# A change to a kernel

A Trainium2 kernel in raw Bass. Each change is traced through the code before it is run; then its result is given, and at the end why.

## The inputs

From the reference program:

~~~python
kernel_name = 'mk_vit_tower_d2_tok_img256_r4_d0c51f'
~~~

The reference program's inputs, by name, type and shape:

~~~text
x: float32 [64, 64, 64, 3]
L0_tok_fc0_w: float32 [3, 64]
L0_tok_fc0_b: float32 [64]
L0_tok_w1r: float32 [4, 64, 64, 16, 16]
L0_tok_w1i: float32 [4, 64, 64, 16, 16]
L0_tok_w2r: float32 [4, 64, 64, 16, 16]
L0_tok_w2i: float32 [4, 64, 64, 16, 16]
L0_tok_pw_w: float32 [4, 64, 64]
L0_tok_pw_b: float32 [4, 64]
L0_tok_gamma: float32 [4, 64]
L0_tok_beta: float32 [4, 64]
L0_tok_fc1_w: float32 [64, 128]
L0_tok_fc1_b: float32 [128]
L0_tok_fc2_w: float32 [128, 1]
L0_tok_fc2_b: float32 [1]
L0_attn_t: float32 [4]
L0_attn_w_qkv: float32 [64, 384]
L0_attn_mem_kv: float32 [2, 4, 32, 4]
L0_attn_w_out: float32 [128, 64]
L0_attn_b_out: float32 [64]
L0_attn_g_out: float32 [64]
L0_attn_g_pre: float32 [64]
L0_ffn_Wg: float32 [8, 64]
L0_ffn_bg: float32 [8]
L0_ffn_W1: float32 [8, 256, 64]
L0_ffn_b1: float32 [8, 256]
L0_ffn_W2: float32 [8, 64, 256]
L0_ffn_b2: float32 [8, 64]
L1_attn_Wq: float32 [64, 64]
L1_attn_bq: float32 [64]
L1_attn_Wk: float32 [64, 64]
L1_attn_bk: float32 [64]
L1_attn_Wv: float32 [64, 64]
L1_attn_bv: float32 [64]
L1_attn_Wo: float32 [64, 64]
L1_attn_bo: float32 [64]
L1_ffn_gate_w: float32 [64, 16]
L1_ffn_gate_b: float32 [16]
L1_ffn_w1: float32 [16, 64, 128]
L1_ffn_b1: float32 [16, 128]
L1_ffn_w2: float32 [16, 128, 64]
L1_ffn_b2: float32 [16, 64]
L1_ffn_gamma: float32 [64]
L1_ffn_beta: float32 [64]
~~~

## The kernel

This version passes the check below. Parts that the changes do not touch are left out, as marked.

~~~python
from contextlib import ExitStack
import numpy as np
import concourse.bass as bass
from concourse import mybir
F32 = mybir.dt.float32
F16 = mybir.dt.float16
ACT = mybir.ActivationFunctionType
ALU = mybir.AluOpType
AX = mybir.AxisListType
P = 128
C = 64
S = 64
# ... lines 13 to 19 left out
Q = 4
GI = 2 * Q
BK = 512
EPS = 1e-5
ENGINES = 5
def dft_constants():
# ... lines 26 to 35 left out
    g0 = np.stack([np.kron(np.eye(2), np.cos(h_ang)), np.kron(np.eye(2), -np.sin(h_ang))], 1)
    cs, sn = np.cos(w_ang), np.sin(w_ang)
    part = np.stack([np.stack([cs, -sn], 1), np.stack([sn, cs], 1)], 0)
# ... lines 39 to 50 left out
def tower_layout(x, fc0_w, fc0_b, w1r, w1i, w2r, w2i, pw_w):
    x, fc0_w, fc0_b, pw_w, w1r, w1i, w2r, w2i = (
        np.asarray(t) for t in (x, fc0_w, fc0_b, pw_w, w1r, w1i, w2r, w2i))
    B = x.shape[0]
# ... lines 55 to 72 left out
def build(nc, d, B, out):
# ... lines 74 to 76 left out
    with ExitStack() as ctx:
        def sem(name):
            return ctx.enter_context(nc.semaphore(name))
# ... lines 80 to 84 left out
        ident = sb("ident", [P, P])
# ... lines 86 to 107 left out
        def at(off, *shape, parts=P):
            n = int(np.prod(shape))
            assert off + n <= ARENA, (off, shape)
            v = arena[0:parts, off:off + n]
            if len(shape) == 2:
                v = v.rearrange("p (a b) -> p a b", a=shape[0])
            if len(shape) == 3:
                v = v.rearrange("p (a b c) -> p a b c", a=shape[0], b=shape[1])
            if len(shape) == 4:
                v = v.rearrange("p (a b c e) -> p a b c e", a=shape[0], b=shape[1], c=shape[2])
            return v
        banks = ctx.enter_context(nc.psum_tensor("bank", [P, 8, BK], F32))
        bank = [banks[:, i, :] for i in range(8)]
        phase_done = sem("phase_done")
        zeroed = sem("zeroed")
        waited = {e.engine: sem(f"waited_{n}") for n, e in (
# ... lines 124 to 140 left out
        g0 = at(1024 + B * K1 + M2 * P + 384, P)
        spec0 = [at(8192 + u * NCH * MB * MC, NCH, MB, 2, K1) for u in range(2)]
        assert 1024 + B * K1 + M2 * P + 512 <= 8192
        def sync_spectrum0(sp):
# ... lines 145 to 153 left out
            for u in range(2):
                half_p = slice(u * C, (u + 1) * C)
# ... lines 156 to 168 left out
        def tensor_spectrum0(pe):
# ... lines 170 to 174 left out
            with pe.Fori(0, NP // 2) as i:
                for u in range(2):
# ... lines 177 to 184 left out
                    for k in range(4):
                        part, wh = k // 2, k % 2
# ... lines 187 to 197 left out
        def vector_spectrum0(dve):
# ... lines 199 to 203 left out
            for u in range(2):
                half_p = slice(u * C, (u + 1) * C)
# ... lines 206 to 214 left out
            with dve.Fori(0, NB // 2 if NB > 1 else 1) as t:
                for u in range(2 if NB > 1 else 1):
                    for k in range(M2):
# ... lines 218 to 220 left out
                        dve.tensor_copy(spec0[u][:, k // 2, :, k % 2, :],
                                        bank[4 + k % 4][:].rearrange("p (b k) -> p b k", b=MB)).then_inc(fc0_copied, 1)
# ... lines 223 to 248 left out
        def sync_mix(sp, l, first):
            def load(c):
                u = c % 3
                if c > 2:
                    sp.wait_ge(mix_done, (l * NCH + c) * 2 - 4)
                sp.dma_start(s_sb[u][:, 0], spec_in[c]).then_inc(s_loaded[u], 16)
                sp.dma_start(w_sb[u], d["w_modes"][l, c]).then_inc(w_loaded[u], 16)
            def store(c):
                for v in range(2):
                    sp.wait_ge(mixed_turned, (l * NCH + c) * 8 + (4 * v + 12))
                    sp.dma_start(spec_out[2 * c + v], m_sb[c % 2][v].rearrange("p b o -> p (b o)")).then_inc(mixed_stored[c % 2], 16)
            for c in range(3):
                load(c)
            for u in range(2):
                half_p = slice(u * C, (u + 1) * C)
                for dst, name in ((gamma, "gamma"), (beta, "beta")):
                    sp.dma_start(dst[half_p, :], d[name][l].rearrange("(c a) -> c a", a=1)).then_inc(layer_loaded, 16)
                if not first:
                    sp.dma_start(wst[half_p, :], d["pw_t"][l]).then_inc(layer_loaded, 16)
                    sp.dma_start(pwb[half_p, :], d["pw_b"][l].rearrange("(c a) -> c a", a=1)).then_inc(layer_loaded, 16)
# ... lines 269 to 273 left out
            sp.sem_inc(waited[sp.engine], 1)
            for u in range(2):
                sp.wait_ge(mixed_stored[u], l * (NCH * 16) + (NCH * 16 + 32))
            sp.sem_inc(waited[sp.engine], 1)
        def tensor_mix(pe, l, first):
            for c in range(NCH):
# ... lines 280 to 284 left out
                for v in range(2):
                    pe.wait_ge(mixed_turned, n * 8 + (4 * v + 4))
                    pe.sem_inc(waited[pe.engine], 1)
# ... lines 288 to 294 left out
        def scalar_mix(act, l, first):
# ... lines 296 to 298 left out
            for c in range(NCH):
                u = c % 3
                act.wait_ge(s_loaded[u], third(l, c))
                act.activation(s_sb[u][0:C, 1], s_sb[u][C:P, 0], ACT.Copy).then_inc(imag_up, 1)
        def vector_mix(dve, l, first):
            if first:
                dve.sem_inc(mixed_turned, 8)
            def rotate(c):
                u = c % 3
                dve.wait_ge(s_loaded[u], third(l, c))
                dve.sem_inc(waited[dve.engine], 1)
                dve.tensor_copy(s_sb[u][C:P, 1], s_sb[u][0:C, 0]).then_inc(real_down, 1)
                dve.wait_ge(imag_up, l * NCH + (c + 1))
                dve.tensor_scalar(s_sb[u][C:P, 0], s_sb[u][C:P, 0], -1.0, None, ALU.mult).then_inc(imag_negated, 1)
# ... lines 313 to 347 left out
        def sync_inverse(sp, l, first):
# ... lines 349 to 354 left out
            def load_group(g, i):
# ... lines 356 to 358 left out
                sp.dma_start(grp[g % 2][:, k2].rearrange("p m b o -> p m (b o)"),
                             spec_out[k2, :, g * (GI * HB):(g + 1) * (GI * HB)].rearrange("m p x -> p m x")).then_inc(grp_loaded[g % 2], 16)
# ... lines 361 to 382 left out
        def fill_basis(eng, u):
            for par in range(2):
                eng.tensor_copy(hin[u][par][FREQ[par]].rearrange("p (h r x) -> p h r x", h=2, r=RP),
                                hpx(fb2[FREQ[par], :]).unsqueeze(2).to_broadcast([C, 2, RP, S])).then_inc(filled[u], 1)
        def gpsimd_inverse(pool, l, first):
            for par in range(2):
                pool.tensor_copy(a2[1][par][CHAN[par]], wst[CHAN[par], :].unsqueeze(2).to_broadcast([C, C, RP])).then_inc(filled[1], 1)
        def tensor_inverse(pe, l, first):
            if first:
                pe.sem_inc(y_done, 8)
            def rows(p):
# ... lines 394 to 397 left out
                pe.sem_inc(waited[pe.engine], 1)
                for r in range(2):
                    for v in range(2):
                        for par in range(2):
                            k_p = slice(v * C, (v + 1) * C)
                            mm = pe.matmul(bank[2 * v + r][FREQ[par], :], ga[k_p, r * S:(r + 1) * S],
                                           grp[p // Q % 2][k_p, :, par * Q + q, :], start=True, stop=True,
                                           tile_position=(v * C, (1 - par) * C))
# ... lines 406 to 409 left out
            def columns(p, T):
# ... lines 411 to 420 left out
                pe.sem_inc(waited[pe.engine], 1)
# ... lines 422 to 436 left out
            pe.matmul(bank[0][:, 0:1], half[:], bn[:, 0:1], start=True, stop=True).then_inc(bn_sum, 1)
            pe.wait_ge(bn_step, l * BN_STEPS + 4)
            pe.matmul(bank[1][:, 0:1], half[:], bn[:, 4:5], start=True, stop=True).then_inc(bn_sum, 1)
        BN_STEPS = 8
        def scalar_inverse(act, l, first):
# ... lines 442 to 444 left out
            def gelu(s):
# ... lines 446 to 449 left out
                if par == 0:
                    act.wait_ge(in_loaded[v], l * (NP * 16) + (p * 16 + 16))
                    act.sem_inc(waited[act.engine], 1)
# ... lines 453 to 466 left out
            for par in range(2):
                act.activation(a2[0][par][CHAN[par]], wst[CHAN[par], :].unsqueeze(2).to_broadcast([C, C, RP]),
                               ACT.Copy).then_inc(filled[0], 1)
# ... lines 470 to 478 left out
            act.sem_inc(waited[act.engine], 1)
            act.activation(bn[:, 6:7], bn[:, 5:6], ACT.Sqrt).then_inc(bn_root, 1)
        def vector_inverse(dve, l, first):
# ... lines 482 to 484 left out
            def turn(p, i):
                n = l * NP + p
                v, half_c, par = i // 4, i // 2 % 2, i % 2
                if i == 0:
                    dve.wait_ge(rows_done, n + 1)
                    dve.wait_ge(y_done, n * 4 + 4)
                c0 = half_c * 16
                dve.transpose(a2[p % 2][par][FREQ[par], v * 32 + c0:v * 32 + c0 + 16, :],
                              banks[FREQ[par], 2 * v:2 * v + 2, :].rearrange("p r (k c) -> p c r k", k=M2)[:, c0:c0 + 16]
                              ).then_inc(rows_turned, 1)
            def moments(p, t):
# ... lines 496 to 498 left out
                dve.bn_stats(stats[:, p * 48 + 6 * t:p * 48 + 6 * t + 6],
                             by_half(yout[p % 2])[:, T // 2, h, T % 2 * BK:T % 2 * BK + BK]).then_inc(y_seen, 1)
# ... lines 501 to 514 left out
            base = l * BN_STEPS
            dve.wait_ge(y_seen, (l + 1) * (NP * 8) + 16)
            dve.sem_inc(waited[dve.engine], 1)
            dve.bn_aggr(bn[:, 0:2], stats[:]).then_inc(bn_step, 1)
            dve.wait_ge(bn_step, base + 1)
            dve.tensor_copy(bn[:, 2:3], bn[:, 0:1]).then_inc(bn_step, 1)
            dve.wait_ge(bn_sum, l * 2 + 1)
            dve.tensor_tensor(bn[:, 3:4], bn[:, 0:1], bank[0][:, 0:1], ALU.subtract).then_inc(bn_step, 1)
            dve.wait_ge(bn_step, base + 3)
            dve.scalar_tensor_tensor(out=bn[:, 4:5], in0=bn[:, 3:4], scalar=bn[:, 3:4], in1=bn[:, 1:2],
                                     op0=ALU.mult, op1=ALU.add).then_inc(bn_step, 1)
            dve.wait_ge(bn_sum, l * 2 + 2)
            dve.tensor_scalar(bn[:, 5:6], bank[1][:, 0:1], EPS, None, ALU.add).then_inc(bn_step, 1)
            dve.wait_ge(bn_root, l + 1)
            dve.reciprocal(bn[:, 7:8], bn[:, 6:7]).then_inc(bn_step, 1)
            dve.wait_ge(bn_step, base + 6)
            dve.tensor_tensor(scale[:], bn[:, 7:8], gamma[:], ALU.mult).then_inc(bn_step, 1)
            dve.wait_ge(bn_step, base + 7)
            dve.tensor_tensor(bn[:, 8:9], scale[:], bank[0][:, 0:1], ALU.mult).then_inc(bn_step, 1)
            dve.wait_ge(bn_step, base + 8)
            dve.tensor_tensor(shift[:], beta[:], bn[:, 8:9], ALU.subtract).then_inc(stat_taken, 1)
            dve.wait_ge(stat_taken, l + 1)
            dve.sem_inc(waited[dve.engine], 1)
# ... lines 538 to 543 left out
        FO = Q * PX
# ... lines 545 to 549 left out
        def sync_forward(sp, lf):
            def load(F, g, q):
                sp.wait_ge(px_turned, (F * Q + q) * 4 + 4)
                sp.dma_start(hf[q], y_dram[g * Q + q]).then_inc(f_loaded[q], 16)
            def store(F, g):
                sp.wait_ge(hdft_turned, F * (2 * Q) + (2 * Q + 2))
                sp.dma_start(spec_in[:, :, g * GI:(g + 1) * GI, :].rearrange("h p b m -> p h (b m)"),
                             xs[g % 2].rearrange("p h b m k -> p h (b m k)")).then_inc(spec_stored[g % 2], 16)
# ... lines 558 to 566 left out
            sp.sem_inc(waited[sp.engine], 1)
        def tensor_forward(pe, lf):
            def w_dft(n, q):
                pe.wait_ge(px_turned, n * 4 + (4 * Q + 4))
                pe.wait_ge(wdft_turned, n * 2 + 2)
                pe.sem_inc(waited[pe.engine], 1)
# ... lines 573 to 580 left out
            def h_dft(n, q):
                pe.wait_ge(wdft_turned, n * 2 + 4)
                pe.wait_ge(hdft_turned, n * 2 + 2)
                pe.sem_inc(waited[pe.engine], 1)
# ... lines 585 to 611 left out
        def vector_forward(dve, lf):
            def px_turn(p, v):
                dve.wait_ge(f_ready, lf * (NP * 4) + (p * 4 + v + 1))
                row = v % 2 * 32 + v // 2 * 16
                dve.transpose(hT[p % 2][:, :, row:row + 16, :].rearrange("p s h c -> p h s c"),
                              hf[p % Q][:, v * 2 * BK:(v + 1) * 2 * BK].rearrange("p (h s x) -> p h s x", h=16, s=2)).then_inc(px_turned, 1)
# ... lines 618 to 646 left out
        HO = FO
# ... lines 648 to 650 left out
        HO += 64
        tokb = [at(HO + u * BK, BK) for u in range(2)]
        RG = GI * 8
        TB = 8
        STEPS = Q * TB
        LAG = 3
        def sync_head(sp):
            for g in range(NG):
                for q in range(Q):
# ... lines 660 to 665 stand in the diff
                g, q, t = n // STEPS, n // TB % Q, n % TB
                pe.wait_ge(e_ready, (g * Q + q) * 2 + t // 4 + 1)
                if n >= NB_F:
                    pe.wait_ge(fc1_gelu, n - NB_F + 1)
                for par in range(2):
                    half_p = slice(par * C, (par + 1) * C)
                    mm = pe.matmul(bank[2 * (n % NB_F) + par], fc1[half_p, :], hf[q][half_p, t * BK:(t + 1) * BK],
                                   start=True, stop=True)
                mm.then_inc(fc1_done, 1)
            def second(n):
# ... lines 676 to 679 left out
                for j in range(4):
                    par, t2 = j // 2, j % 2
                    row = w // 4 * 4 + w % 2 * 2 + w // 2 % 2
                    mm = pe.matmul(bank[6 + g % 2][32 * j:32 * j + 32, :], win[:, 31 - row:63 - row],
                                   gb[(n + t2) % NB_G][:, par * BK:(par + 1) * BK], start=(w == 0), stop=(w == 15),
                                   tile_position=(0, 32 * j))
# ... lines 686 to 711 left out
        def vector_head(dve):
# ... lines 713 to 715 left out
            for g in range(NG):
# ... lines 717 to 719 left out
                dve.tensor_scalar(tokb[g % 2], bank[6 + g % 2], fc2b[:], None, ALU.add).then_inc(tok_ready, 1)
# ... lines 721 to 727 left out
                pool.wait_ge(tok_stored[u], NG // 2 * 64)
        tok = nc.dram_tensor("tok", [B * S, S], F32, kind="Internal").ap().rearrange("(a r) x -> a (r x)", r=GI)
        NT = B * S // P
        TG = NT // 4
        HD, HEADS, MEM = 32, 4, 4
        HID = HEADS * HD
        E0, E1 = 8, 16
        h_tok = at(0, NT, C)
# ... lines 736 to 742 stand in the diff
        gpre_b = at(TO, C); TO += C
        gout_b = at(TO, C); TO += C
        bout_b = at(TO, C); TO += C
        memk = at(TO, MEM); TO += MEM
# ... lines 747 to 753 stand in the diff
        w2 = [at(TO, 16, C), at(TO + 16 * C, 16, C)]; TO += 32 * C
        b2 = [at(TO, C, parts=E0), at(TO + C, C, parts=E1)]; TO += 2 * C
        wqT, wkT, wvT, woT = (at(TO + i * C, C, parts=C) for i in range(4)); TO += 4 * C
        wqk0 = at(TO, 2, parts=C); TO += 2
        bqk0_b = at(TO, 2); TO += 2
        bq_c, bk_c = at(TO, 1, parts=C), at(TO + 1, 1, parts=C); TO += 2
        bv_b, bo_b, gamma_b, beta_b = (at(TO + i * C, C) for i in range(4)); TO += 4 * C
# ... lines 761 to 772 stand in the diff
            return v.unsqueeze(2).to_broadcast([P, NT, C])
# ... lines 774 to 782 stand in the diff
            load(gout_b, row("g_out").to_broadcast([P, C]))
            load(bout_b, row("b_out").to_broadcast([P, C]))
            load(memk, d["mem_k"])
            for u in range(4):
                load(vmem[u // 2][u % 2], d["mem_v"].unsqueeze(1).to_broadcast([MEM, GI // 2, HID]))
# ... lines 788 to 795 stand in the diff
                load(w2[m], d[f"w2_{m}"])
                load(b2[m], d[f"b2_{m}"])
            for dst, name in ((wqT, "wq_t"), (wkT, "wk_t"), (wvT, "wv_t"), (woT, "wo_t")):
                load(dst, d[name])
            load(wqk0, d["wqk0"])
            load(fold_y, d["c_fold"])
            load(bqk0_b, row("bqk0").to_broadcast([P, 2]))
            load(bq_c, d["bq"].rearrange("(c a) -> c a", a=1))
# ... lines 804 to 810 stand in the diff
            dve.tensor_reduce(red[:, 0, :], src, AX.X, ALU.add).then_inc(ln_step, 1)
            dve.wait_ge(ln_step, base + LN["sum"])
            dve.tensor_scalar(red[:, 1, :], red[:, 0, :], -1.0 / C, None, ALU.mult).then_inc(ln_step, 1)
            dve.wait_ge(ln_step, base + LN["mean"])
            dve.tensor_tensor(dst, src, over_c(red[:, 1, :]), ALU.add).then_inc(ln_step, 1)
            dve.wait_ge(ln_step, base + LN["centre"])
            dve.tensor_tensor(sq, dst, dst, ALU.mult).then_inc(ln_step, 1)
            dve.wait_ge(ln_step, base + LN["square"])
            dve.tensor_reduce(red[:, 2, :], sq, AX.X, ALU.add).then_inc(ln_step, 1)
            dve.wait_ge(ln_step, base + LN["sumsq"])
            dve.tensor_scalar(red[:, 3, :], red[:, 2, :], 1.0 / C, EPS, ALU.mult, ALU.add).then_inc(ln_step, 1)
            dve.wait_ge(ln_step, base + LN["root"])
            dve.reciprocal(red[:, 5, :], red[:, 4, :]).then_inc(ln_step, 1)
            dve.wait_ge(ln_step, base + LN["inverse"])
            dve.tensor_tensor(dst, dst, over_c(red[:, 5, :]), ALU.mult).then_inc(ln_step, 1)
            dve.wait_ge(ln_step, base + LN["scale"])
        def scalar_norm(act, k):
            act.wait_ge(ln_step, k * NLN + LN["var"])
            act.activation(red[:, 4, :], red[:, 3, :], ACT.Sqrt).then_inc(ln_step, 1)
        RMS, NRMS = steps("square", "sumsq", "root", "floor", "inverse", "scale")
        def vector_rms(dve, k, src):
            base = k * NRMS
            dve.tensor_tensor(sq, src, src, ALU.mult).then_inc(rms_step, 1)
            dve.wait_ge(rms_step, base + RMS["square"])
            dve.tensor_reduce(red[:, 2, :], sq, AX.X, ALU.add).then_inc(rms_step, 1)
            dve.wait_ge(rms_step, base + RMS["root"])
            dve.tensor_scalar(red[:, 5, :], red[:, 4, :], 1e-12, None, ALU.max).then_inc(rms_step, 1)
            dve.wait_ge(rms_step, base + RMS["floor"])
            dve.reciprocal(red[:, 6, :], red[:, 5, :]).then_inc(rms_step, 1)
            dve.wait_ge(rms_step, base + RMS["inverse"])
            dve.tensor_scalar(red[:, 7, :], red[:, 6, :], float(C) ** 0.5, None, ALU.mult).then_inc(rms_step, 1)
            dve.wait_ge(rms_step, base + RMS["scale"])
        def scalar_rms(act, k):
            act.wait_ge(rms_step, k * NRMS + RMS["sumsq"])
            act.activation(red[:, 4, :], red[:, 2, :], ACT.Sqrt).then_inc(rms_step, 1)
        A, NA = steps("xr", "xn", "turn", "xT", "proj", "k_max", "k_top", "k_sub", "k_exp", "k_sum", "k_inv", "kT", "kT_copy",
                      "ctx", "ctx_scale", "ctx_mask", "q_max", "q_sub", "q_exp", "q_sum", "q_inv", "q_scale", "q_norm",
                      "qT", "qT_copy", "att", "att_copy", "out", "out_bias")
        lane_bank = (bank[0:4], bank[4:8])
        next_free = [work]
        def lanes(*shape, parts=P):
# ... lines 852 to 858 stand in the diff
        kTs = lanes(GI, HID, parts=C + MEM)
        ctx_s = lanes(GI, HID)
        qs = lanes(4, HID)
        qst = lanes(4, 16)
        qT = lanes(BK)
        attT = lanes(BK)
        SCALE = HD ** -0.5
        def tensor_attention(pe):
            with pe.Fori(0, TG // 2) as r:
                def at_(u, s):
                    pe.wait_ge(attn_step[u], r * NA + A[s])
                    pe.sem_inc(waited[pe.engine], 1)
# ... lines 871 to 910 left out
        def scalar_attention(act):
            with act.Fori(0, TG // 2) as r:
                at_ = lambda u, s: act.wait_ge(attn_step[u], r * NA + A[s])
                for u in range(2):
                    at_(u, "turn")
                    act.activation(xTs[u], lane_bank[u][0][0:C, :], ACT.Copy).then_inc(attn_step[u], 1)
# ... lines 917 to 923 left out
                    c.then_inc(attn_step[u], 1)
                for u in range(2):
                    at_(u, "q_sub")
                    act.activation(qs[u], qs[u], ACT.Exp).then_inc(attn_step[u], 1)
                for u in range(2):
                    at_(u, "qT")
                    act.activation(qT[u], lane_bank[u][1][:], ACT.Copy).then_inc(attn_step[u], 1)
                for u in range(2):
# ... lines 932 to 938 stand in the diff
            vector_norm(dve, 0, h_tok, x_tok)
            vector_rms(dve, 0, x_tok)
            with dve.Fori(0, TG // 2) as r:
                at_ = lambda u, s: dve.wait_ge(attn_step[u], r * NA + A[s])
                then = lambda u, ins: ins.then_inc(attn_step[u], 1)
                k_of = lambda u: lane_bank[u][1][:].rearrange("p (b n) -> p b n", b=GI)
                q_of = lambda u: lane_bank[u][2][:].rearrange("p (a e) -> p a e", e=HD)
                qs_of = lambda u: qs[u].rearrange("p t (a e) -> p (t a) e", e=HD)
# ... lines 947 to 1003 left out
            for u in range(2):
                dve.wait_ge(attn_step[u], TG // 2 * NA + 1)
            vector_rms(dve, 1, o_tok)
            for i, (a, b) in enumerate(((o_tok, over_c(red[:, 7, :])), (o_tok, row4(gout_b, NT)))):
                dve.tensor_tensor(a, a, b, ALU.mult).then_inc(attn_end, 1)
                dve.wait_ge(attn_end, i + 1)
            dve.tensor_tensor(o_tok, o_tok, x_tok, ALU.add).then_inc(attn_end, 1)
            dve.wait_ge(attn_end, 3)
            dve.tensor_tensor(h_tok, h_tok, o_tok, ALU.add).then_inc(attn_end, 1)
# ... lines 1013 to 1067 stand in the diff
            def pick(s, one, i, n):
                then(dve.tensor_reduce(tp[:, i, :], s, AX.X, ALU.max))
                at_("m" + n)
                then(dve.tensor_tensor(one, s, e(tp[:, i, :]), ALU.is_equal))
                at_("eq" + n)
                then(dve.tensor_tensor(w, one, rk, ALU.mult))
                at_("rk" + n)
                then(dve.tensor_reduce(tp[:, 2, :], w, AX.X, ALU.max))
# ... lines 1076 to 1081 stand in the diff
            then(dve.tensor_tensor(lo, sc, w, ALU.mult))
            at_("rest")
            then(dve.scalar_tensor_tensor(out=lo, in0=o1, scalar=-3.0e38, in1=lo, op0=ALU.mult, op1=ALU.add))
            at_("low")
            pick(lo, o2, 1, "2")
            then(dve.tensor_tensor(tp[:, 3, :], tp[:, 1, :], tp[:, 0, :], ALU.subtract))
            at_("p")
            then(dve.tensor_scalar(tp[:, 5, :], tp[:, 4, :], 1.0, None, ALU.add))
            at_("p1")
            then(dve.reciprocal(tp[:, 6, :], tp[:, 5, :]))
            at_("r1")
            then(dve.tensor_tensor(tp[:, 7, :], tp[:, 4, :], tp[:, 6, :], ALU.mult))
            at_("r2")
            then(dve.tensor_tensor(w, o1, e(tp[:, 6, :]), ALU.mult))
            at_("c1")
# ... lines 1097 to 1103 stand in the diff
        ST = 8
        NST = TG * ST
        PAIRS = (4, 8)
        AHEAD = 2
        def pair_of(m, i):
            return m * TG * PAIRS[0] + i // HT[m]
# ... lines 1110 to 1117 stand in the diff
        def tensor_experts(pe, m):
# ... lines 1119 to 1139 stand in the diff
                if i % ST == 0 and g0 + G > 1:
                    pe.wait_ge(ysum_copied, g0 + G - 1)
                pe.wait_ge(relu_done[n % 2], n // 2 + 1)
                for a in range(2):
                    mm = pe.matmul(bank[6 + G % 2][a * C:(a + 1) * C, :], w2[m][:, (i % ST // H * 2 + a) * H + i % H, :],
                                   hid[n % 4][:, a * BK:(a + 1) * BK], start=(i % ST == 0), stop=(a == 1 and i % ST == ST - 1),
# ... lines 1146 to 1201 stand in the diff
                    act.wait_ge(hid_done, n + 1)
# ... lines 1203 to 1211 stand in the diff
        def vector_experts(dve, m):
# ... lines 1213 to 1244 stand in the diff
                    dve.wait_ge(hid_done, n + 1)
                    if n >= 4:
                        dve.wait_ge(ex_used, n - 3)
# ... lines 1248 to 1255 stand in the diff
        next_free[0] = work
        qT1, kT1 = lanes(BK, parts=C), lanes(BK, parts=C)
        v1 = lanes(GI, C, parts=C)
        zt = lanes(4, 2)
        mk = lanes(4)
        pr = lanes(4, C)
        ps_ = lanes(4, 4)
        pT = lanes(BK, parts=C)
        oT = lanes(BK, parts=C)
        ob = lanes(4, C)
        def tensor_self(pe):
            with pe.Fori(0, TG // 2) as r:
                def at_(u, s):
                    pe.wait_ge(self_step[u], r * NF + F[s])
                    pe.sem_inc(waited[pe.engine], 1)
# ... lines 1271 to 1306 left out
        def scalar_self(act):
            with act.Fori(0, TG // 2) as r:
                at_ = lambda u, s: act.wait_ge(self_step[u], r * NF + F[s])
                for u in range(2):
                    at_(u, "turn")
                    act.activation(xTs[u], lane_bank[u][0][0:C, :], ACT.Copy).then_inc(self_step[u], 1)
# ... lines 1313 to 1318 left out
                for u in range(2):
                    at_(u, "pT")
                    act.activation(pT[u], lane_bank[u][2][0:C, :], ACT.Copy).then_inc(self_step[u], 1)
                for u in range(2):
                    at_(u, "att")
                    act.activation(oT[u], lane_bank[u][3][0:C, :], ACT.Copy).then_inc(self_step[u], 1)
        def vector_self(dve):
            with dve.Fori(0, TG // 2) as r:
# ... lines 1327 to 1365 left out
                for u in range(2):
                    at_(u, "out")
                    then(u, dve.tensor_tensor(ob[u], lane_bank[u][0][:, 0:4 * C].rearrange("p (t c) -> p t c", t=4), row4(bo_b), ALU.add))
                for u in range(2):
                    at_(u, "bias")
                    hg = h_tok[:, bass.ds(r * 8 + 4 * u, 4), :]
                    then(u, dve.tensor_tensor(hg, hg, ob[u], ALU.add))
            for u in range(2):
                dve.wait_ge(self_step[u], TG // 2 * NF + 1)
# ... lines 1375 to 1393 stand in the diff
            scalar_rms(act, 1)
            for m in range(2):
                if m == 1:
                    scalar_norm(act, 2)
                    scalar_self(act)
# ... lines 1399 to 1408 stand in the diff
                if m == 1:
# ... lines 1410 to 1417 stand in the diff
                if m == 0:
                    dve.tensor_tensor(h_tok, h_tok, o_tok, ALU.add).then_inc(fin_step, 1)
                    dve.wait_ge(fin_step, 1)
            dve.tensor_scalar(x_tok[:, :, C - 1], x63, 1.0, None, ALU.mult).then_inc(ones_set, 1)
            dve.wait_ge(ones_set, 4)
            dve.tensor_tensor(x_tok, x_tok, o_tok, ALU.add).then_inc(fin_step, 1)
            dve.wait_ge(fin_step, 2)
            vector_norm(dve, 4, x_tok, o_tok)
            dve.tensor_tensor(o_tok, o_tok, row4(gamma_b, NT), ALU.mult).then_inc(fin_step, 1)
            dve.wait_ge(fin_step, 3)
            dve.tensor_tensor(o_tok, o_tok, row4(beta_b, NT), ALU.add).then_inc(fin_step, 1)
            dve.wait_ge(fin_step, 4)
            dve.tensor_tensor(h_tok, h_tok, o_tok, ALU.add).then_inc(fin_step, 2)
# ... lines 1431 to 1524 left out
def pair_layout(w, b):
    E, _, H = w.shape
# ... lines 1527 to 1529 left out
def kernel(x, **inputs):
# ... lines 1531 to 1549 left out
    E, H, _ = W1.shape
# ... lines 1551 to 1567 left out
    B = x.shape[0]
# ... lines 1569 to 1572 left out
~~~

## The check

Each version is built for the chip and then run in the instruction-level simulator with its race detector on. The run must end, and the outputs must be finite and agree with the reference within bounds. A version can fail by a data race, a semaphore race, a deadlock, NaN or inf, wrong values, a read of memory that it has not written, or a refusal by the build. The simulator fills memory that was never written with NaN and refuses most reads of bytes that still belong to an earlier tile.

## Change 1, to the kernel above

~~~diff
--- before.py
+++ after.py
@@ -660,6 +660,8 @@
                     if g > 0:
                         sp.wait_ge(fc1_done, (g - 1) * STEPS + q * TB + TB)
                     sp.dma_start(hf[q], y_dram[g * Q + q]).then_inc(e_loaded[q], 16)
+                if g == 1:
+                    sync_load_weights(sp)
         def tensor_head(pe):
             pe.wait_ge(fc2_ready, 2)
             def first(n):
@@ -736,7 +738,8 @@
         x_tok = at(NT * C, NT, C)
         o_tok = at(2 * NT * C, NT, C)
         sq = at(3 * NT * C, NT, C)
-        TO = 4 * NT * C
+        work = 4 * NT * C
+        TO = HO + 2 * BK
         red = at(TO, 8, NT); TO += 8 * NT
         wqkv = at(TO, 3 * HID, parts=C); TO += 3 * HID
         w_out = at(TO, C); TO += C
@@ -747,7 +750,7 @@
         memk_max = at(TO, 4); TO += 4
         headmask = at(TO, HID); TO += HID
         wg = [at(TO, E0, parts=C), at(TO + E0, E1, parts=C)]; TO += E0 + E1
-        bg_b = [at(TO, E0), at(TO + E0, E1)]; TO += E0 + E1
+        wg63 = [at(TO, E0, parts=C), at(TO + E0, E1, parts=C)]; TO += E0 + E1
         w1 = [at(TO, 8, P), at(TO + 8 * P, 8, P)]; TO += 2 * 8 * P
         w63 = [at(TO, 8, P), at(TO + 8 * P, 8, P)]; TO += 2 * 8 * P
         fold_y = at(TO, C); TO += C
@@ -761,12 +764,11 @@
         rank = at(TO, E1); TO += E1
         xgs = [at(TO + u * 4 * C, 4, C) for u in range(2)]; TO += 8 * C
         xTs = [at(TO + u * BK, BK, parts=C) for u in range(2)]; TO += 2 * BK
-        xg, xT = xgs[0], xTs[0]
-        work = TO
-        tok_loaded, ln_step, rms_step = sem("tok_loaded"), sem("ln_step"), sem("rms_step")
+        upper = TO
+        tok_loaded, tail_loaded, ln_step, rms_step = sem("tok_loaded"), sem("tail_loaded"), sem("ln_step"), sem("rms_step")
         attn_step = [sem("attn_step_even"), sem("attn_step_odd")]
         self_step = [sem("self_step_even"), sem("self_step_odd")]
-        gate_step, top_step, attn_end = sem("gate_step"), sem("top_step"), sem("attn_end")
+        top_step, attn_end = sem("top_step"), sem("attn_end")
         def steps(*names):
             return {n: i + 2 for i, n in enumerate(names)}, len(names)
         def over_c(v):
@@ -774,9 +776,10 @@
         def row4(v, n=4, w=C):
             return v.unsqueeze(1).to_broadcast([v.shape[0], n, w])
         def sync_load_tokens(sp):
-            load = lambda dst, src: sp.dma_start(dst, src).then_inc(tok_loaded, 16)
+            sp.dma_start(h_tok, tok.rearrange("a (r x) -> (a r) x", r=GI).rearrange("(t p) c -> p t c", p=P)).then_inc(tok_loaded, 16)
+        def sync_load_weights(sp):
+            load = lambda dst, src: sp.dma_start(dst, src).then_inc(tail_loaded, 16)
             row = lambda name: d[name].rearrange("(a c) -> a c", a=1)
-            load(h_tok, tok.rearrange("a (r x) -> (a r) x", r=GI).rearrange("(t p) c -> p t c", p=P))
             load(wqkv, d["w_qkv"])
             load(w_out, d["w_out"])
             load(gpre_b, row("g_pre").to_broadcast([P, C]))
@@ -788,8 +791,9 @@
             load(headmask, d["c_headmask"])
             load(rank, d["c_rank"].to_broadcast([P, E1]))
             for m in range(2):
-                load(wg[m], d[f"wg{m}"])
-                load(bg_b[m], row(f"bg{m}").to_broadcast([P, (E0, E1)[m]]))
+                load(wg[m][0:C - 1], d[f"wg{m}"][0:C - 1])
+                load(wg[m][C - 1:C], row(f"bg{m}"))
+                load(wg63[m][0:C - 1], d[f"wg{m}"][C - 1:C].to_broadcast([C - 1, (E0, E1)[m]]))
                 load(w1[m], d[f"w1_{m}"])
                 for a in range(2):
                     load(w63[m][a * C:a * C + C - 1].rearrange("p i h -> p (i h)"), d[f"w63_{m}"][a:a + 1].to_broadcast([C - 1, 8 * P]))
@@ -804,7 +808,7 @@
             load(bk_c, d["bk"].rearrange("(c a) -> c a", a=1))
             for dst, name in ((bv_b, "bv"), (bo_b, "bo"), (gamma_b, "ln_gamma"), (beta_b, "ln_beta")):
                 load(dst, row(name).to_broadcast([P, C]))
-        N_TOK = 16 * (7 + 4 + 2 + 14 + 4 + 3 + 2 + 4)
+        N_TAIL = 16 * (6 + 4 + 2 + 16 + 4 + 3 + 2 + 4)
         LN, NLN = steps("sum", "mean", "centre", "square", "sumsq", "var", "root", "inverse", "scale")
         def vector_norm(dve, k, src, dst):
             base = k * NLN
@@ -852,7 +856,9 @@
             n, start = int(np.prod(shape)), next_free[0]
             next_free[0] += 2 * n
             return [at(start + u * n, *shape, parts=parts) for u in range(2)]
+        next_free[0] = upper
         vkv = [lanes(4, HID) for u in range(2)]
+        next_free[0] = work
         vmem = [[v[C:C + MEM] for v in lane] for lane in vkv]
         ke = lanes(GI, C + MEM)
         kst = lanes(4, GI)
@@ -932,7 +938,8 @@
                     at_(u, "att")
                     act.activation(attT[u], lane_bank[u][2][:], ACT.Copy).then_inc(attn_step[u], 1)
         def vector_attention(dve):
-            dve.wait_ge(tok_loaded, N_TOK)
+            dve.wait_ge(tok_loaded, 16)
+            dve.wait_ge(tail_loaded, N_TAIL)
             dve.tensor_reduce(memk_max[:, 0:1], memk, AX.X, ALU.max).then_inc(attn_step[0], 1)
             dve.wait_ge(attn_step[0], 1)
             dve.sem_inc(attn_step[1], 1)
@@ -1013,55 +1020,103 @@
             dve.wait_ge(attn_end, 4)
         ME = (E0, E1)
         HT = (2, 1)
-        G, NGS = steps("xg", "turn", "xT", "gate", "score")
         T_, NTS = steps("m1", "eq1", "rk1", "top1", "oh1", "keep", "rest", "low", "m2", "eq2", "rk2", "top2", "oh2",
                         "diff", "p", "p1", "r1", "r2", "c1", "c2", "comb")
         W = work
-        score, s2, oh1, oh2, tw = (at(W + i * NT * E1, NT, E1) for i in range(5)); W += 5 * NT * E1
+        s2, oh1, oh2, tw = (at(W + i * NT * E1, NT, E1) for i in range(4)); W += 4 * NT * E1
         comb = at(W, NT, E1); W += NT * E1
         tp = at(W, 8, NT); W += 8 * NT
         hid = [at(W + i * 2 * BK, 2 * BK) for i in range(4)]; W += 8 * BK
-        x_sc = [at(W + i * 4 * P, 4, 2, C) for i in range(3)]; W += 12 * P
-        xeT = [at(W + i * BK, BK) for i in range(3)]; W += 3 * BK
-        combT = at(W, BK, parts=E1); W += BK
+        xe = [at(W + i * BK, BK) for i in range(3)]; W += 3 * BK
+        xT2 = at(W, TG, BK); W += TG * BK
+        combT = at(W, TG, BK, parts=E1); W += TG * BK
         yT = at(W, BK); W += BK
         x63 = at(W, NT); W += NT
-        w1_ready, ones_set, x_scaled, x_turned, x_copied = (
-            sem("w1_ready"), sem("ones_set"), sem("x_scaled"), sem("x_turned"), sem("x_copied"))
-        hid_done, ex_used, relu_done = sem("hid_done"), sem("ex_used"), [sem("relu_by_act"), sem("relu_by_dve")]
-        c_turned, c_copied = sem("c_turned"), sem("c_copied")
+        assert W <= HO + 2 * BK
+        combB = [at(upper + i * 8 * BK, 8, BK) for i in range(2)]
+        comb_dram = [nc.dram_tensor(f"comb{m}", [(E0, E1)[m], TG * BK], F32, kind="Internal").ap() for m in range(2)]
+        w1_ready, ones_set, x_turned, x_copied = sem("w1_ready"), sem("ones_set"), sem("x_turned"), sem("x_copied")
+        score_done, c_turned, c_copied, comb_stored = sem("score_done"), sem("c_turned"), sem("c_copied"), sem("comb_stored")
+        comb_loaded = [[sem(f"comb_loaded{u}{h}") for h in range(2)] for u in range(2)]
+        x_scaled, hid_done, ex_used, relu_done = sem("x_scaled"), sem("hid_done"), sem("ex_used"), [sem("relu_by_act"), sem("relu_by_dve")]
         y_sum, ysum_copied, ysum_turned, ysum_taken = sem("y_sum"), sem("ysum_copied"), sem("ysum_turned"), sem("ysum_taken")
+        FREE = (0, 2, 3, 4)
         def tensor_gate(pe, m):
-            with pe.Fori(0, TG) as g:
-                def at_(s):
-                    pe.wait_ge(gate_step, (m * TG + g) * NGS + G[s])
-                    pe.sem_inc(waited[pe.engine], 1)
-                at_("xg")
+            E = ME[m]
+            def turn(g):
+                if g > 3:
+                    pe.wait_ge(x_copied, m * TG + g - 3)
                 for t in range(4):
-                    mm = pe.transpose(bank[0][0:C, t * P:(t + 1) * P], xg[:, t, :], ident[:])
-                mm.then_inc(gate_step, 1)
-                at_("xT")
+                    for a in range(2):
+                        mm = pe.matmul(bank[FREE[g % 4]][a * C:(a + 1) * C, t * P:(t + 1) * P], x_tok[:, g * 4 + t, :], ident[:],
+                                       start=True, stop=True, tile_position=(0, a * C))
+                mm.then_inc(x_turned, 1)
+            def scores(g):
+                pe.wait_ge(x_copied, m * TG + g + 1)
                 for t in range(4):
-                    mm = pe.matmul(bank[1][:, t * ME[m]:(t + 1) * ME[m]], xT[:, t * P:(t + 1) * P], wg[m], start=True, stop=True)
-                mm.then_inc(gate_step, 1)
+                    mm = pe.matmul(bank[1][:, (g * 4 + t) * E:(g * 4 + t + 1) * E], xT2[0:C, g, t * P:(t + 1) * P], wg[m],
+                                   start=True, stop=True)
+                mm.then_inc(score_done, 1)
+            pe.wait_ge(w1_ready, 6)
+            pe.wait_ge(ones_set, 1 + 2 * m)
+            for g in range(3):
+                turn(g)
+            for g in range(TG):
+                if g + 3 < TG:
+                    turn(g + 3)
+                scores(g)
+        def tensor_comb(pe, m):
+            pe.wait_ge(top_step, m * NTS + T_["comb"])
+            for g in range(TG):
+                if g > 3:
+                    pe.wait_ge(c_copied, m * TG + g - 3)
+                for t in range(4):
+                    mm = pe.transpose(bank[FREE[g % 4]][0:ME[m], t * P:(t + 1) * P], comb[:, g * 4 + t, 0:ME[m]], ident[:])
+                mm.then_inc(c_turned, 1)
         def scalar_gate(act, m):
-            with act.Fori(0, TG) as g:
-                act.wait_ge(gate_step, (m * TG + g) * NGS + G["turn"])
-                act.activation(xT, bank[0][0:C, :], ACT.Copy).then_inc(gate_step, 1)
-        def vector_gate(dve, m):
-            with dve.Fori(0, TG) as g:
-                base = (m * TG + g) * NGS
-                dve.wait_ge(gate_step, base + 1)
-                dve.tensor_scalar(xg, x_tok[:, bass.ds(g * 4, 4), :], 1.0, None, ALU.mult).then_inc(gate_step, 1)
-                dve.wait_ge(gate_step, base + G["gate"])
-                dve.tensor_tensor(score[:, bass.ds(g * 4, 4), 0:ME[m]], bank[1][:, 0:4 * ME[m]].rearrange("p (t e) -> p t e", t=4),
-                                  row4(bg_b[m], 4, ME[m]), ALU.add).then_inc(gate_step, 1)
+            for g in range(TG):
+                act.wait_ge(x_turned, m * TG + g + 1)
+                act.activation(xT2[:, g, :], bank[FREE[g % 4]], ACT.Copy).then_inc(x_copied, 1)
+        def scalar_comb(act, m):
+            for g in range(TG):
+                act.wait_ge(c_turned, m * TG + g + 1)
+                act.activation(combT[0:ME[m], g, :], bank[FREE[g % 4]][0:ME[m], :], ACT.Copy).then_inc(c_copied, 1)
+        def sync_comb(sp, m):
+            pairs = PAIRS[m]
+            by_pair = comb_dram[m].rearrange("(p a) n -> a p n", a=2)
+            def store(g):
+                sp.wait_ge(c_copied, m * TG + g + 1)
+                sp.dma_start(comb_dram[m][:, g * BK:(g + 1) * BK], combT[0:ME[m], g, :]).then_inc(comb_stored, 16)
+            def load(g):
+                sp.wait_ge(comb_stored, (m * TG + g + 1) * 16)
+                if g > 1:
+                    sp.wait_ge(x_scaled, m * TG * PAIRS[0] + (g - 1) * pairs)
+                for h in range(2):
+                    part = slice(h * pairs // 2, (h + 1) * pairs // 2)
+                    for a in range(2):
+                        sp.dma_start(combB[g % 2][a * C:(a + 1) * C, part],
+                                     by_pair[a:a + 1, part, g * BK:(g + 1) * BK].to_broadcast([C, pairs // 2, BK])
+                                     ).then_inc(comb_loaded[g % 2][h], 16)
+            store(0)
+            load(0)
+            store(1)
+            load(1)
+            for g in range(2, TG):
+                store(g)
+            for g in range(2, TG):
+                load(g)
+        def vector_ones(dve, m):
+            if m == 1:
+                dve.tensor_scalar(x63, x_tok[:, :, C - 1], 1.0, None, ALU.mult).then_inc(ones_set, 1)
+                dve.wait_ge(ones_set, 2)
+            dve.memset(x_tok[:, :, C - 1:C], 1.0).then_inc(ones_set, 1)
         def vector_top2(dve, m):
             E = ME[m]
             base = m * NTS
+            score = bank[1][:, 0:NT * E].rearrange("p (t e) -> p t e", t=NT)
             f = lambda v: v[:, :, 0:E]
             e = lambda v: v.unsqueeze(2).to_broadcast([P, NT, E])
-            sc, lo, o1, o2, w, cb = (f(v) for v in (score, s2, oh1, oh2, tw, comb))
+            sc, lo, o1, o2, w, cb = score, f(s2), f(oh1), f(oh2), f(tw), f(comb)
             rk = rank[:, 0:E].unsqueeze(1).to_broadcast([P, NT, E])
             at_ = lambda s: dve.wait_ge(top_step, base + T_[s])
             then = lambda ins: ins.then_inc(top_step, 1)
@@ -1076,6 +1131,7 @@
                 at_("top" + n)
                 then(dve.tensor_tensor(one, w, e(tp[:, 2, :]), ALU.is_equal))
                 at_("oh" + n)
+            dve.wait_ge(score_done, (m + 1) * TG)
             pick(sc, o1, 0, "1")
             then(dve.tensor_scalar(w, o1, -1.0, 1.0, ALU.mult, ALU.add))
             at_("keep")
@@ -1097,7 +1153,6 @@
             then(dve.tensor_tensor(lo, o2, e(tp[:, 7, :]), ALU.mult))
             at_("c2")
             then(dve.tensor_tensor(cb, w, lo, ALU.add))
-            at_("comb")
         def scalar_top2(act, m):
             act.wait_ge(top_step, m * NTS + T_["diff"])
             act.activation(tp[:, 4, :], tp[:, 3, :], ACT.Exp).then_inc(top_step, 1)
@@ -1110,8 +1165,9 @@
         def last_step(k):
             return 2 * k + 2 if k < TG * PAIRS[0] else NST + k - TG * PAIRS[0] + 1
         def gpsimd_weights(pool):
-            pool.wait_ge(tok_loaded, N_TOK)
+            pool.wait_ge(tail_loaded, N_TAIL)
             for m in range(2):
+                pool.tensor_tensor(wg[m][0:C - 1], wg[m][0:C - 1], wg63[m][0:C - 1], ALU.subtract).then_inc(w1_ready, 1)
                 for a in range(2):
                     rows = slice(a * C, a * C + C - 1)
                     pool.tensor_tensor(w1[m][rows], w1[m][rows], w63[m][rows], ALU.subtract).then_inc(w1_ready, 1)
@@ -1119,21 +1175,14 @@
             E, H = ME[m], HT[m]
             first_pair, pairs = m * TG * PAIRS[0], TG * PAIRS[m]
             n0, g0 = m * NST, m * TG
-            def turn(k):
-                pe.wait_ge(x_scaled, k + 1)
-                if k > 0:
-                    pe.wait_ge(x_copied, k)
-                for t in range(4):
-                    mm = pe.transpose(bank[0][:, t * P:(t + 1) * P], x_sc[k % 3][:, t].rearrange("p a c -> p (a c)"), ident[:])
-                mm.then_inc(x_turned, 1)
             def hidden(i):
                 n, k = n0 + i, pair_of(m, i)
-                pe.wait_ge(x_copied, k + 1)
+                pe.wait_ge(x_scaled, k + 1)
                 if n > 1:
                     pe.wait_ge(relu_done[n % 2], n // 2)
                 for a in range(2):
                     half_p = slice(a * C, (a + 1) * C)
-                    mm = pe.matmul(bank[2 + n % 2 * 2 + a], w1[m][half_p, i % ST, :], xeT[k % 3][half_p, :], start=True, stop=True)
+                    mm = pe.matmul(bank[2 + n % 2 * 2 + a], w1[m][half_p, i % ST, :], xe[k % 3][half_p, :], start=True, stop=True)
                 mm.then_inc(hid_done, 1)
             def second(i):
                 n, G = n0 + i, i // ST
@@ -1146,56 +1195,36 @@
                                    tile_position=(0, a * C))
                 mm.then_inc(ex_used, 1)
             def bias(G):
-                pe.wait_ge(c_copied, g0 + G + 1)
-                pe.matmul(bank[6 + G % 2][0:C, :], b2[m], combT[0:E], start=False, stop=True,
+                pe.matmul(bank[6 + G % 2][0:C, :], b2[m], combT[0:E, G, :], start=False, stop=True,
                           tile_position=(0, 0)).then_inc(y_sum, 1)
-            def turn_comb(G):
+            def turn_y(G):
+                pe.wait_ge(ysum_copied, g0 + G + 1)
                 if g0 + G > 0:
                     pe.wait_ge(ysum_taken, g0 + G)
                 for t in range(4):
-                    mm = pe.transpose(bank[1][0:E, t * P:(t + 1) * P], comb[:, G * 4 + t, 0:E], ident[:])
-                mm.then_inc(c_turned, 1)
-            def turn_y(G):
-                pe.wait_ge(ysum_copied, g0 + G + 1)
-                pe.wait_ge(c_copied, g0 + G + 1)
-                for t in range(4):
                     mm = pe.matmul(bank[1][:, t * C:(t + 1) * C], yT[:, t * P:(t + 1) * P], fold_y, start=True, stop=True)
                 mm.then_inc(ysum_turned, 1)
-            pe.wait_ge(w1_ready, 4)
-            for k in range(AHEAD):
-                turn(first_pair + k)
+            pe.wait_ge(c_copied, g0 + TG)
             for i in range(NST + 2):
                 G, S_ = i // ST, i % ST
                 if i < NST:
                     hidden(i)
-                    k = pair_of(m, i) + AHEAD
-                    if i % H == 0 and k < first_pair + pairs:
-                        turn(k)
                 if i >= 2:
                     second(i - 2)
                     if (i - 2) % ST == ST - 1:
                         bias((i - 2) // ST)
                 if S_ == 4 and G > 0:
                     turn_y(G - 1)
-                if S_ == 6:
-                    turn_comb(G)
             turn_y(TG - 1)
         def scalar_experts(act, m):
             H = HT[m]
             first_pair, pairs = m * TG * PAIRS[0], TG * PAIRS[m]
             n0, g0 = m * NST, m * TG
-            def copy_x(k):
-                act.wait_ge(x_turned, k + 1)
-                if k >= 3:
-                    act.wait_ge(hid_done, last_step(k - 3))
-                act.activation(xeT[k % 3], bank[0], ACT.Copy).then_inc(x_copied, 1)
             def copy_y(G):
                 act.wait_ge(y_sum, g0 + G + 1)
                 if g0 + G > 0:
                     act.wait_ge(ysum_turned, g0 + G)
                 act.activation(yT, bank[6 + G % 2], ACT.Copy).then_inc(ysum_copied, 1)
-            for k in range(AHEAD):
-                copy_x(first_pair + k)
             for i in range(NST):
                 G, S_, n = i // ST, i % ST, n0 + i
                 if n % 2 == 0:
@@ -1203,9 +1232,6 @@
                     if n >= 4:
                         act.wait_ge(ex_used, n - 3)
                     act.activation(hid[n % 4], banks[:, 2:4, :].rearrange("p a b -> p (a b)"), ACT.Relu).then_inc(relu_done[0], 1)
-                k = pair_of(m, i) + AHEAD
-                if i % H == 0 and k < first_pair + pairs:
-                    copy_x(k)
                 if S_ == 2 and G > 0:
                     copy_y(G - 1)
             copy_y(TG - 1)
@@ -1213,32 +1239,24 @@
             E, H = ME[m], HT[m]
             first_pair, pairs = m * TG * PAIRS[0], TG * PAIRS[m]
             n0, g0 = m * NST, m * TG
-            if m == 1:
-                dve.tensor_scalar(x63, x_tok[:, :, C - 1], 1.0, None, ALU.mult).then_inc(ones_set, 1)
-                dve.wait_ge(ones_set, 2)
-            dve.memset(x_tok[:, :, C - 1:C], 1.0).then_inc(ones_set, 1)
-            dve.wait_ge(ones_set, 1 + 2 * m)
             def scale_x(k):
                 G, p = (k - first_pair) // PAIRS[m], (k - first_pair) % PAIRS[m]
+                h = p // (PAIRS[m] // 2)
+                if p % (PAIRS[m] // 2) == 0:
+                    dve.wait_ge(comb_loaded[G % 2][h], (m * TG // 2 + G // 2) * 32 + 32)
                 if k >= 3:
-                    dve.wait_ge(x_turned, k - 2)
-                dve.tensor_tensor(x_sc[k % 3], x_tok[:, G * 4:G * 4 + 4, :].unsqueeze(2).to_broadcast([P, 4, 2, C]),
-                                  comb[:, G * 4:G * 4 + 4, 2 * p:2 * p + 2].unsqueeze(3).to_broadcast([P, 4, 2, C]),
-                                  ALU.mult).then_inc(x_scaled, 1)
-            def copy_comb(G):
-                dve.wait_ge(c_turned, g0 + G + 1)
-                if g0 + G > 0:
-                    dve.wait_ge(y_sum, g0 + G)
-                dve.tensor_scalar(combT[0:E], bank[1][0:E, :], 1.0, None, ALU.mult).then_inc(c_copied, 1)
+                    dve.wait_ge(hid_done, last_step(k - 3))
+                dve.tensor_tensor(xe[k % 3], xT2[:, G, :], combB[G % 2][:, p, :], ALU.mult).then_inc(x_scaled, 1)
             def take_y(G):
                 dve.wait_ge(ysum_turned, g0 + G + 1)
                 dve.tensor_scalar(o_tok[:, G * 4:G * 4 + 4, :], bank[1][:, 0:4 * C].rearrange("p (t c) -> p t c", t=4),
                                   1.0, None, ALU.mult).then_inc(ysum_taken, 1)
-            for k in range(3):
+            dve.wait_ge(x_copied, g0 + TG)
+            for k in range(AHEAD):
                 scale_x(first_pair + k)
             for i in range(NST):
                 G, S_, n = i // ST, i % ST, n0 + i
-                k = pair_of(m, i) + 3
+                k = pair_of(m, i) + AHEAD
                 if i % H == 0 and k < first_pair + pairs:
                     scale_x(k)
                 if n % 2 == 1:
@@ -1248,8 +1266,6 @@
                     dve.tensor_scalar(hid[n % 4], banks[:, 4:6, :].rearrange("p a b -> p (a b)"), 0.0, None, ALU.max).then_inc(relu_done[1], 1)
                 if S_ == 5 and G > 0:
                     take_y(G - 1)
-                if S_ == 6:
-                    copy_comb(G)
             take_y(TG - 1)
         F, NF = steps("xg", "turn", "xT", "proj", "qT", "kT", "v", "zero_sum", "zero_test", "mask", "score", "s_max", "s_sub", "s_exp",
                       "s_sum", "s_inv", "s_mask", "s_norm", "pT", "pT_copy", "att", "att_copy", "out", "bias", "add")
@@ -1375,19 +1391,24 @@
         fin_step, out_stored = sem("fin_step"), sem("out_stored")
         def tail_sync(sp):
             sync_load_tokens(sp)
+            for m in range(2):
+                sync_comb(sp, m)
             sp.wait_ge(fin_step, 6)
             sp.dma_start(out.rearrange("(t p) c -> p t c", p=P), h_tok).then_inc(out_stored, 16)
             sp.wait_ge(out_stored, 16)
         def tail_tensor(pe):
-            pe.wait_ge(tok_loaded, N_TOK)
+            pe.wait_ge(tok_loaded, 16)
+            pe.wait_ge(tail_loaded, N_TAIL)
             tensor_attention(pe)
             for m in range(2):
                 if m == 1:
                     tensor_self(pe)
                 tensor_gate(pe, m)
+                tensor_comb(pe, m)
                 tensor_experts(pe, m)
         def tail_scalar(act):
-            act.wait_ge(tok_loaded, N_TOK)
+            act.wait_ge(tok_loaded, 16)
+            act.wait_ge(tail_loaded, N_TAIL)
             scalar_norm(act, 0)
             scalar_rms(act, 0)
             scalar_attention(act)
@@ -1399,10 +1420,11 @@
                 scalar_norm(act, (1, 3)[m])
                 scalar_gate(act, m)
                 scalar_top2(act, m)
+                scalar_comb(act, m)
                 scalar_experts(act, m)
             scalar_norm(act, 4)
         def tail_vector(dve):
-            for s in (ln_step, rms_step, gate_step, top_step, *self_step):
+            for s in (ln_step, rms_step, top_step, *self_step):
                 dve.sem_inc(s, 1)
             vector_attention(dve)
             for m in range(2):
@@ -1410,8 +1432,7 @@
                     vector_norm(dve, 2, h_tok, x_tok)
                     vector_self(dve)
                 vector_norm(dve, (1, 3)[m], h_tok, x_tok)
-                vector_gate(dve, m)
-                dve.wait_ge(gate_step, (m + 1) * (TG * NGS) + 1)
+                vector_ones(dve, m)
                 vector_top2(dve, m)
                 vector_experts(dve, m)
                 dve.wait_ge(ysum_taken, (m + 1) * TG)
~~~

### Trace

1. The diff in order:
   - `sync_head` issues `sync_load_weights` at `g == 1`.
   - `work` becomes `4 * NT * C`, and weights start at `HO + 2 * BK`.
   - `bg_b` gives way to `wg63`. `xg`/`xT` are dropped and `upper` is added.
   - New `tail_loaded`; `gate_step` goes. The token load is split from the weight loads, with `N_TAIL` for the latter.
   - `vkv` moves to `upper`.
   - New `xT2`, `combT` [TG, BK], `xe`, `combB`, DRAM `comb_dram`, and semaphores `score_done`, `comb_stored`, `comb_loaded`.
   - Gate, comb transposes, top2 and experts are rewritten over banks 0 to 7. `sync_comb` moves comb through DRAM.
   - `tail_*` follows.

2. Sizes. `score = bank[1][:, 0:NT * E]` must fit 512 columns with E=16, so NT is at most 32. The definition of B is `B = x.shape[0]`, 64 for these inputs. NT=32, TG=8 is taken as the working value. Then `work` = 8192. The expert area is s2/oh1/oh2/tw 2048, comb 512, tp 256, hid 4096, xe 1536, xT2 4096, combT 4096, yT 512, x63 32, ending at 25376. The assert compares this with `HO + 2 * BK`, whose middle term is left out. The attention lanes from 8192 are 1088+64+2048+2048+1024+128+1024+1024 = 8448, ending at 16640. That is below the weight start if the assert holds. ARENA is also unprinted.

3. Do the loads at `g == 1` overwrite live head data? `tokb` ends exactly at `HO + 2 * BK`, where `red` begins. Before this point SP waits `fc1_done` up to 32, which needs `e_ready`, hence engines already in the head. No printed head buffer lies above. Closed on the printed lines.

4. Load count. First loads: wqkv, w_out, gpre, gout, bout, memk = 6. vmem gives 4; headmask and rank give 2. Per m there are wg, the bias row, wg63, w1, two w63, w2 and b2 = 8, so 16. The rest is 4+3+2+4. That equals `N_TAIL`, and the only waits are for the total, so sharing `tail_loaded` is harmless.

5. Gate algebra and `w1_ready`. Rows 0 to 62 become wg minus row 63, row 63 holds the bias, and `x_tok[..., 63]` is 1. The centred x sums to zero, so the score is unchanged up to rounding. Pool increments 3 per m, 6 in total, and PE waits 6. `ones_set` runs 1 (m=0), 2 and 3 (m=1), 4 at restore. PE waits 1 and 3. Each fits.

6. Gate PSUM. `turn(g)` writes bank FREE[g%4] in halves at tile columns 0 and 64; each is a [128,64] stationary against `ident`. `start=True` clears bits, but nothing accumulates across these groups. g=4 waits `x_copied` 1, the copy of g=0 out of bank 0. g=7 waits 4, the copy out of bank 4. Scores fill bank 1 at `(g*4+t)*E`, last 496 to 511 for m=1. DVE reads only after `score_done` (m+1)*8, with one PSUM input per instruction. Comb transposes start after PE has observed every `x_copied`. No bank conflict.

7. Expert loop, m=0. DVE scales k=0,1. At i=0 it scales k=2; at i=2, k=3, waiting `hid_done` last_step(0)=2, which PE meets with hidden(0) and hidden(1), both needing only k=0. In m=1 at i=5, k is the pair-5 index plus 2, and the slot wait is last_step of three pairs back, again already issuable. PE waits `c_copied` g0+8 before using `combT` and banks 2 to 5. `turn_y(G)` waits `ysum_taken` g0+G, replacing the wait that left with `turn_comb`. No cycle.

8. `combB` slots. load(2), m=0 waits `x_scaled` 4, so group 0 is consumed from slot 0. load(7) waits 24, groups 0 to 5, so slot 1 is free. Each half gets two DMAs, 32 counts, on `comb_loaded[g % 2][h]`. DVE waits (G//2)*32+32. The next load of that slot is issued only after DVE consumed the previous one, so these waits each see one complete set.

9. Now `comb_stored`. Every store ends `.then_inc(comb_stored, 16)`. load waits `comb_stored, (m * TG + g + 1) * 16`. Trips for m=0:
   - store(0), then load(0) waits 16. One store is in flight; exact.
   - store(1), then load(1) waits 32. The first store was observed; exact.
   - `for g in range(2, TG): store(g)` issues stores 2,3,4,5,6,7. Between them stand only `c_copied` waits, raised by ACT, which say nothing about a DMA having landed.
   - load(2) waits 48, with up to six stores able to raise the one semaphore from 32 to 128.

10. Can the wait for 48 be met without store(2)? Sixteen counts from store(3), or a mixture from several, reach 48 as well. The Trainium skill's DMA page says that two DMAs in flight sharing one semaphore let such a wait pass before the earlier one has landed, and that completion is not FIFO per issuing engine. Does a shared queue order them? The same page says it does not. Nothing later closes this: load(3) waits 64 under the same condition, and only load(7), waiting 128, sees the full total.

11. Consequence. load(2) reads `comb_dram[0]` columns 1024 to 1535, which store(2) writes. Its only ordering is that ambiguous wait, so a DRAM read-after-write is also unordered. The fault at the wait itself is the semaphore: different increments can satisfy it. m=1 repeats it at load(2) with (8+3)*16 = 176. Elsewhere the code splits semaphores per slot (`e_loaded[q]`, `comb_loaded[u][h]`) or waits totals, so the detector has no such wait to meet earlier in the printed lines.

12. Weighing. Arena sizes are unprinted and leave a small chance of a build refusal. Banks, counts and slots close. The remaining fault is structural: intermediate waits on `comb_stored` while six unordered stores increment it. This should be reported as a semaphore race, with the DRAM data race as its companion. Values in a simulator that completes DMAs in order might be right, yet the race detector should stop the run.

Verdict before the run: it fails with a semaphore race (chance of passing: 14 in 100).

### Result

The version failed with a semaphore race.

~~~text
SemaphoreRace: SP (I-1359) waits for semaphore $197 comb_stored >= 48, which can be met by SP (I-1347) (incremented it to 48) and also by SP (I-1357) (incremented it to 128): on hardware the wait may pass after either.
~~~

## Trying a fix

Steps 9 and 10 found it: 48 is `load(2)`'s wait for m=0, raised to 48 by I-1347 and to 128 by I-1357, the eighth store's total. The repair must make `load(2)` onwards wait for all `TG` stores; m=1 repeats the slip at 176.

~~~diff
--- before.py
+++ after.py
@@ -1089,5 +1089,5 @@
                 sp.dma_start(comb_dram[m][:, g * BK:(g + 1) * BK], combT[0:ME[m], g, :]).then_inc(comb_stored, 16)
             def load(g):
-                sp.wait_ge(comb_stored, (m * TG + g + 1) * 16)
+                sp.wait_ge(comb_stored, (m * TG + (g + 1 if g < 2 else TG)) * 16)
                 if g > 1:
                     sp.wait_ge(x_scaled, m * TG * PAIRS[0] + (g - 1) * pairs)
~~~

Loads 0 and 1 keep waits that only the stores issued so far can meet. Loads 2 to 7 now wait for 128 or 256, which needs every increment, so the DRAM reads are ordered too. No deadlock comes in: all `c_copied` increments precede the expert loop. `combT` is rewritten in m=1 only after these totals. What remains is a fault hidden in the later expert or self-attention code, or rounding that swaps a top-two choice. Chance of passing: 86 in 100.

The patched version passed the check.

The pass confirms that the total waits end the race at `comb_stored`, with no deadlock; the patched version was not run on a chip. The patch cures the fault, but `load(2)` to `load(6)` also wait for later stores, whose columns they do not read. Two clauses of the try are too wide. The repair need not wait for all `TG` stores, since a semaphore for each store would also make every wait exact. And "only after these totals" holds for 128, while 256 also counts stores that read the m=1 `combT`.

## Why change 1 failed

The deciding rule is on the Trainium skill's DMA page: completion is not FIFO per issuing engine, and DMAs in flight that share a semaphore can satisfy a wait before the intended one lands. Before the change `combT` was copied out of PSUM for each group, with no trip through DRAM and so no store to wait for.

A chip could meet this fault, though none was run: `load(2)` may read columns of `comb_dram[0]` that store(2) has not yet written, and so put wrong gate weights into `combB`.

The trace in hindsight. The trace's verdict was right, and steps 9 and 10 decided it. The last count in the message fits the working value of TG=8 in step 2. Steps 2 and 3 rested partly on left-out lines, the arena size and the offset `HO`; since the patched version built and passed, the doubt about a build refusal is settled. The message reports only the semaphore race; the companion DRAM hazard of step 11 is read from the code.

To carry over. When a change issues several DMAs in a row on one semaphore, check each wait below the total: unless earlier completions were waited for before later issues, another DMA's increments can meet it, even on the same queue.
